# Order of the last batch's expert combines, shared-expert add and layer-norm statistics at the Vector engine's tail

A Trainium2 kernel in raw Bass, reviewed for correctness before it was run.

## The reference

~~~python
import numpy as np
import jax
import jax.numpy as jnp
def _softmax(x, axis=-1):
    return jax.nn.softmax(x, axis=axis)
def _gelu(x):
    return jax.nn.gelu(x, approximate=True)
def _silu(x):
    return jax.nn.silu(x)
def _sigmoid(x):
    return jax.nn.sigmoid(x)
def _layernorm(x, axis=-1, eps=1e-05):
    m = jnp.mean(x, axis=axis, keepdims=True)
    v = jnp.var(x, axis=axis, keepdims=True)
    return (x - m) / jnp.sqrt(v + eps)
def _scatter_add(tgt, idx, src, axis=0):
    return tgt.at[idx].add(src)
def _segment_sum(src, seg, n):
    return jax.ops.segment_sum(src, seg, n)
kernel_name = 'mk_seq_postln_d1_jaxref_r4_4b3da6'
def setup_inputs(seed: int=0):
    np.random.seed(seed)
    _w = jnp.asarray
    def _L0_attn_setup():
        import jax, jax.numpy as jnp
        import numpy as np
        EMBED = 256
        HEADS = 16
        HDIM = EMBED // HEADS
        B, S = (4, 1024)
        key = jax.random.key(seed)
        ks = jax.random.split(key, 11)
        scale = 1.0 / np.sqrt(EMBED)
        def lin(k):
            return jax.random.uniform(k, (EMBED, EMBED), jnp.float32, -scale, scale)
        def bias(k):
            return jax.random.uniform(k, (EMBED,), jnp.float32, -scale, scale)
        return {'x': jax.random.normal(ks[0], (B, S, EMBED), jnp.float32), 'Wq': lin(ks[1]), 'bq': bias(ks[2]), 'Wk': lin(ks[3]), 'bk': bias(ks[4]), 'Wv': lin(ks[5]), 'bv': bias(ks[6]), 'Wg': lin(ks[7]), 'bg': bias(ks[8]), 'Wo': lin(ks[9]), 'bo': bias(ks[10])}
    _L0_attn_in = _L0_attn_setup()
    def _L0_ffn_setup():
        import jax, jax.numpy as jnp
        import numpy as np
        from jax import lax
        DIM = 256
        N_EXPERTS = 16
        TOPK = 4
        N_GROUPS = 4
        TOPK_GROUPS = 2
        ROUTE_SCALE = 1.0
        INTER = 128
        SHARED_INTER = 2 * INTER
        def _gate(x, gate_w):
            T = x.shape[0]
            logits = x @ gate_w.T
            scores = jax.nn.softmax(logits.astype(jnp.float32), axis=-1)
            original_scores = scores
            g = scores.reshape(T, N_GROUPS, N_EXPERTS // N_GROUPS)
            group_scores = g.max(axis=-1)
            _, gidx = lax.top_k(group_scores, TOPK_GROUPS)
            gmask = jnp.zeros_like(group_scores).at[jnp.arange(T)[:, None], gidx].set(1.0)
            masked = (g * gmask[..., None]).reshape(T, N_EXPERTS)
            _, indices = lax.top_k(masked, TOPK)
            weights = jnp.take_along_axis(original_scores, indices, axis=1)
            weights = weights * ROUTE_SCALE
            return (weights.astype(x.dtype), indices)
        key = jax.random.key(seed)
        ks = jax.random.split(key, 8)
        s = lambda fan_in: 1.0 / np.sqrt(fan_in)
        return {'x': jax.random.normal(ks[0], (2, 256, DIM), dtype=jnp.float32), 'gate_w': jax.random.normal(ks[1], (N_EXPERTS, DIM), dtype=jnp.float32) * s(DIM), 'w1': jax.random.normal(ks[2], (N_EXPERTS, DIM, INTER), dtype=jnp.float32) * s(DIM), 'w2': jax.random.normal(ks[3], (N_EXPERTS, INTER, DIM), dtype=jnp.float32) * s(INTER), 'w3': jax.random.normal(ks[4], (N_EXPERTS, DIM, INTER), dtype=jnp.float32) * s(DIM), 'ws1': jax.random.normal(ks[5], (DIM, SHARED_INTER), dtype=jnp.float32) * s(DIM), 'ws2': jax.random.normal(ks[6], (SHARED_INTER, DIM), dtype=jnp.float32) * s(SHARED_INTER), 'ws3': jax.random.normal(ks[7], (DIM, SHARED_INTER), dtype=jnp.float32) * s(DIM)}
    _L0_ffn_in = _L0_ffn_setup()
    _d = {'L0_attn_x': _L0_attn_in['x'], 'L0_attn_Wq': _L0_attn_in['Wq'], 'L0_attn_bq': _L0_attn_in['bq'], 'L0_attn_Wk': _L0_attn_in['Wk'], 'L0_attn_bk': _L0_attn_in['bk'], 'L0_attn_Wv': _L0_attn_in['Wv'], 'L0_attn_bv': _L0_attn_in['bv'], 'L0_attn_Wg': _L0_attn_in['Wg'], 'L0_attn_bg': _L0_attn_in['bg'], 'L0_attn_Wo': _L0_attn_in['Wo'], 'L0_attn_bo': _L0_attn_in['bo'], 'L0_ffn_gate_w': _L0_ffn_in['gate_w'], 'L0_ffn_w1': _L0_ffn_in['w1'], 'L0_ffn_w2': _L0_ffn_in['w2'], 'L0_ffn_w3': _L0_ffn_in['w3'], 'L0_ffn_ws1': _L0_ffn_in['ws1'], 'L0_ffn_ws2': _L0_ffn_in['ws2'], 'L0_ffn_ws3': _L0_ffn_in['ws3']}
    _x0 = _d['L0_attn_x']
    _d['L0_attn_x'] = jax.random.normal(jax.random.fold_in(jax.random.key(seed), 1), (8, 512, 256), dtype=_x0.dtype)
    del _x0
    return _d
def reference(L0_attn_x, L0_attn_Wq, L0_attn_bq, L0_attn_Wk, L0_attn_bk, L0_attn_Wv, L0_attn_bv, L0_attn_Wg, L0_attn_bg, L0_attn_Wo, L0_attn_bo, L0_ffn_gate_w, L0_ffn_w1, L0_ffn_w2, L0_ffn_w3, L0_ffn_ws1, L0_ffn_ws2, L0_ffn_ws3):
    def _L0_attn_ref(x, Wq, bq, Wk, bk, Wv, bv, Wg, bg, Wo, bo):
        import jax, jax.numpy as jnp
        import numpy as np
        EMBED = 256
        HEADS = 16
        HDIM = EMBED // HEADS
        B, S = (4, 1024)
        b, s, _ = x.shape
        def split_heads(t):
            return t.reshape(b, s, HEADS, HDIM).transpose(0, 2, 1, 3)
        q = split_heads(x @ Wq + bq)
        k = split_heads(x @ Wk + bk)
        v = split_heads(x @ Wv + bv)
        q = jax.nn.elu(q) + 1.0
        k = jax.nn.elu(k) + 1.0
        kv = jnp.einsum('bhsd,bhse->bhde', k, v)
        attn = jnp.einsum('bhsd,bhde->bhse', q, kv)
        attn = attn.transpose(0, 2, 1, 3).reshape(b, s, EMBED)
        gate = jax.nn.sigmoid(x @ Wg + bg)
        out = gate * attn @ Wo + bo
        return out
    def _L0_ffn_ref(x, gate_w, w1, w2, w3, ws1, ws2, ws3):
        import jax, jax.numpy as jnp
        import numpy as np
        from jax import lax
        DIM = 256
        N_EXPERTS = 16
        TOPK = 4
        N_GROUPS = 4
        TOPK_GROUPS = 2
        ROUTE_SCALE = 1.0
        INTER = 128
        SHARED_INTER = 2 * INTER
        def _gate(x, gate_w):
            T = x.shape[0]
            logits = x @ gate_w.T
            scores = jax.nn.softmax(logits.astype(jnp.float32), axis=-1)
            original_scores = scores
            g = scores.reshape(T, N_GROUPS, N_EXPERTS // N_GROUPS)
            group_scores = g.max(axis=-1)
            _, gidx = lax.top_k(group_scores, TOPK_GROUPS)
            gmask = jnp.zeros_like(group_scores).at[jnp.arange(T)[:, None], gidx].set(1.0)
            masked = (g * gmask[..., None]).reshape(T, N_EXPERTS)
            _, indices = lax.top_k(masked, TOPK)
            weights = jnp.take_along_axis(original_scores, indices, axis=1)
            weights = weights * ROUTE_SCALE
            return (weights.astype(x.dtype), indices)
        shape = x.shape
        xt = x.reshape(-1, DIM)
        T = xt.shape[0]
        weights, indices = _gate(xt, gate_w)
        c = jnp.zeros((T, N_EXPERTS), dtype=xt.dtype)
        c = c.at[jnp.arange(T)[:, None], indices].add(weights)
        h1 = jnp.einsum('td,edi->tei', xt, w1)
        h3 = jnp.einsum('td,edi->tei', xt, w3)
        a = jax.nn.silu(h1) * h3
        y = jnp.einsum('tei,eid,te->td', a, w2, c)
        z = jax.nn.silu(xt @ ws1) * (xt @ ws3) @ ws2
        return (y + z).reshape(shape)
    x = L0_attn_x
    x = _layernorm(x + _L0_attn_ref(x, L0_attn_Wq, L0_attn_bq, L0_attn_Wk, L0_attn_bk, L0_attn_Wv, L0_attn_bv, L0_attn_Wg, L0_attn_bg, L0_attn_Wo, L0_attn_bo), axis=-1)
    x = _layernorm(x + _L0_ffn_ref(x, L0_ffn_gate_w, L0_ffn_w1, L0_ffn_w2, L0_ffn_w3, L0_ffn_ws1, L0_ffn_ws2, L0_ffn_ws3), axis=-1)
    return x
_drawn_inputs = setup_inputs
def setup_inputs(seed=0):
    import zlib
    import numpy as np
    out = dict(_drawn_inputs(seed))
    spreads = {}
    factors = {'L0_attn_bq': 5.237, 'L0_attn_bk': 6.473, 'L0_attn_bo': 64.0}
    for name, (base, spread) in spreads.items():
        noise = np.random.default_rng([zlib.crc32(name.encode()), seed]).standard_normal(out[name].shape)
        drawn = base * np.exp(spread * noise) if base else spread * noise
        out[name] = jnp.asarray(drawn.astype(out[name].dtype))
    for name, factor in factors.items():
        out[name] = (out[name] * factor).astype(out[name].dtype)
    return out
~~~

## The kernel before

This version passed the check below.

Parts that the change does not touch are left out, as marked.

~~~python
from contextlib import ExitStack
import concourse.bass as bass
from concourse import mybir
F32 = mybir.dt.float32
HI = mybir.dt.float16
LO = mybir.dt.bfloat16
U32 = mybir.dt.uint32
I32 = mybir.dt.int32
ALU = mybir.AluOpType
ACT = mybir.ActivationFunctionType
AX_X = mybir.AxisListType.X
P = 128
LN_EPS = 1e-5
HDIM = 16
GROUPS = 4
TOP_GROUPS = 2
TOP_K = 4
TAKEN = -1.0
FILLER = -2.0
GATING_STEPS = 16
GATE_SCALE = 64.0
SLOT_STEPS = 3
RANK_AT = 256
LIST_AT = 320
SUM_FROM = 3
GATHER_FROM = 21
GATHER_HEAD = 12
def attention_and_experts(nc: bass.Bass, x, Wq, bq, Wk, bk, Wv, bv, Wg, bg, Wo, bo,
                          gate_w, w1, w2, w3, ws1, ws2, ws3, plan_consts, out):
    NB, S, D = x.shape
    KC = D // P
    TT = S // P
    E, _, INTER = w1.shape
    SHARED = ws1.shape[1] // INTER
    NCH = SHARED + E
    PAIRS = NCH // 2
    NT = NB * TT
    PAIR = 2 * P
    MOST = NB * S // PAIR
    REGION = (MOST + 1) * PAIR
    SLOTS = PAIR + E * REGION
    NPAIR = NT * TOP_K // 2 + E
    CANDS = E * MOST // P
    RING = 4
    EARLY = NB - 1
    GROUPS_OF_PAIRS = NPAIR // RING
    FILLED = 16 * (1 + E)
    assert (P, KC, TT, E, INTER, SHARED) == (128, 2, 4, 16, 128, 2) and NPAIR == RING * GROUPS_OF_PAIRS
    assert NB == 8 and PAIRS == 9 and S == 512 and CANDS == 2 and GROUPS_OF_PAIRS == 2 * (NB + 2)
    def pairs_until(k):
        return TOP_K * P // PAIR * (k + 1) + E - 1
    W13 = 2 * KC * INTER
    WCOLS = W13 + D
    EG = E // GROUPS
    xs_dram = nc.dram_tensor("expert_in", (SLOTS, D), F32, kind="Internal").ap()
    ys_dram = nc.dram_tensor("expert_out", (NPAIR * PAIR, D), F32, kind="Internal").ap()
    with ExitStack() as ctx:
        def sb(name, shape, dt=F32):
            return ctx.enter_context(nc.sbuf_tensor(name, shape, dt))
        def bank(name):
            return ctx.enter_context(nc.psum_tensor(name, [P, 512], F32))
        def sem(name):
            return ctx.enter_context(nc.semaphore(name))
        x_all = sb("x_all", [P, NB, TT, D])
        x_in = sb("x_in", [P, TT, D])
        xT_hi = sb("xT_hi", [P, KC, NB, S], HI)
# ... lines 67 to 99 left out
        wait_pad = sb("wait_pad", [P, 1])
        bn = sb("bn", [P, TT, 6])
        mv = sb("mv", [P, TT, 2])
        var_eps = sb("var_eps", [P, TT])
# ... lines 104 to 117 left out
        g_sel = sb("g_sel", [P, TT, GROUPS])
        masked = sb("masked", [P, TT, E + 8 - TOP_K])
        top8 = sb("top8", [P, TT, 8])
        marked = sb("marked", [P, TT, E + 8 - TOP_K])
        sel_all = sb("sel_all", [P, NB, TT, E], HI)
        c_all = sb("c_all", [P, NB, TT, E])
# ... lines 124 to 146 left out
        slot8 = sb("slot8", [P, NB, TT, 8])
        slots = sb("slots", [P, NB, TT, TOP_K], U32)
        result_of = sb("result_of", [P, NB, TT, TOP_K], U32)
        c_of_slot = sb("c_of_slot", [P, NT, TOP_K])
        pair_chunk = sb("pair_chunk", [1, NPAIR, 1], I32)
        pair_row = sb("pair_row", [1, NPAIR, 1], I32)
# ... lines 153 to 161 left out
        ys = [buf[:, :, :].rearrange(flat)[:, i * 2 * D:(i + 1) * 2 * D].rearrange("p (t d) -> p t d", t=2)
              for buf in (k_exp, q_exp) for i in range(2)]
        y_got = [buf[:, :, :].rearrange(flat).rearrange("p (k d) -> p k d", k=TOP_K) for buf in (q_fm, gate)]
        y_got += [wa_flat[:, i * TOP_K * D:(i + 1) * TOP_K * D].rearrange("p (k d) -> p k d", k=TOP_K)
                  for i in range(2)]
        o_sb = gated[:, :, :].rearrange(flat).rearrange("p (t d) -> p t d", t=TT)
# ... lines 168 to 226 left out
        def stage_sources(m):
            if isinstance(m, int) and m == 0:
                return [(ws1[:, s * INTER:(s + 1) * INTER], ws3[:, s * INTER:(s + 1) * INTER],
                         ws2[s * INTER:(s + 1) * INTER, :]) for s in range(SHARED)]
# ... lines 231 to 235 left out
        def _(sp):
# ... lines 237 to 287 left out
            for b in range(NB):
                sp.wait_ge(dispatched[b], 16 * TT * TOP_K)
            sp.wait_ge(zero_filled, FILLED)
            sp.wait_ge(kv_summed, NB)
# ... lines 292 to 300 left out
        def _(pool):
# ... lines 302 to 333 left out
            def dispatch(some):
                for k, j in some:
                    b, t = k // TT, k % TT
                    if t == 0 and j == 0:
                        pool.wait_ge(slots_ready, b + 1)
                        pool.wait_ge(x1_ready, b + 1)
                    pool.indirect_dma_start(xs_dram, bass.IndirectOffsetOnAxis(ap=slots[:, b, t, j:j + 1], axis=0),
                                            x_all[:, b, t, :], None).then_inc(dispatched[b], 16)
            def product_done(step):
                if step % 2 == 0 or step < 4:
# ... lines 344 to 346 left out
            def gather(k):
# ... lines 348 to 351 left out
                if k >= RING:
                    pool.wait_ge(combined, TOP_K * (k - RING + 1))
                for j in range(TOP_K):
                    n = TOP_K * k + j
                    if n == GATHER_HEAD + TT * TOP_K * b and 0 < b:
                        rstd_of(NB + b - 1)
                    step = 2 * GATHER_FROM + n
                    if step < 2 * NPAIR:
                        product_done(step)
                    pool.indirect_dma_start(y_got[i][:, j, :], None, ys_dram[0:pairs_until(k) * PAIR, :],
                                            bass.IndirectOffsetOnAxis(ap=result_of[:, b, t, j:j + 1], axis=0)
                                            ).then_inc(y_gathered[i], 16)
            rows = [(k, j) for k in range(NT) for j in range(TOP_K)]
            for b in range(3):
                rstd_of(b)
# ... lines 367 to 372 left out
            for b in range(3, NB):
# ... lines 374 to 393 left out
                send_after(attended, KC * b + 2)
            for g in range(SHARED * EARLY):
                send_after(h1_ready, g + 1, 2)
                if g == 1:
                    rstd_of(NB - 1)
                else:
                    send_after(h3_ready, g + 1, 2)
                if g >= 4 and g % 2 == 1:
                    send_after(down_done, (g - 3) // 2, 1)
            dispatch(rows[sent:])
# ... lines 404 to 411 left out
        def _(act):
# ... lines 413 to 423 left out
            def normalize_x1(b):
                act.wait_ge(rstd_ready, b + 1)
                for t in range(TT):
                    last = act.activation(x_all[:, b, t, :], x_all[:, b, t, :], ACT.Identity, bias=shift[:, t:t + 1],
                                          scale=rstd[:, t:t + 1])
                last.then_inc(x1_ready, 1)
# ... lines 430 to 514 left out
            routing_exp(NB - 1)
            for g in range(3, SHARED * EARLY):
                shared(g)
            def xst_hi(g, r):
# ... lines 519 to 533 left out
            def final_norm(b, t):
                if t == 0:
                    act.wait_ge(rstd_ready, NB + b + 1)
                    if late(b, 1):
                        act.wait_ge(out_stored, 16 * b)
                last = act.activation(o_sb[:, t, :], x_all[:, b, t, :], ACT.Identity, bias=shift[:, t:t + 1],
                                      scale=rstd[:, t:t + 1])
                if t == TT - 1:
# ... lines 542 to 562 left out
            def two_groups(q, norm=None, store=None, last=False):
                for i in range(2 * RING):
                    pair(RING * q + i, i % RING, q + i // RING, not (last and i >= 2 * RING - 2))
                    if store is not None and i == 1:
                        store_out(store)
                    if norm is not None and i >= RING:
                        final_norm(norm, i - RING)
            act.wait_ge(k_ready, NB)
# ... lines 571 to 585 left out
            store_out(b)
            for g in range(SHARED * EARLY, SHARED * NB):
                shared(g)
            for n in range(b + 1, NB):
# ... lines 590 to 593 left out
        def _(dve):
# ... lines 595 to 611 left out
            def norm_moments(ln):
                dve.wait_ge(bn_ready, ln + 1)
                dve.memset(wait_pad[:, :], 0.0)
                for t in range(TT):
                    last = dve.bn_aggr(mv[:, t, :], bn[:, t, :])
                last.then_inc(mv_ready, 1)
            def x_plus_bias(b):
                dve.wait_ge(x_transposed, KC * (b + 1))
                dve.tensor_tensor(x_all[:, b, :, :], x_in[:, :, :],
                                  b_o[:, :].unsqueeze(1).to_broadcast([P, TT, D]), ALU.add).then_inc(x_biased, 1)
            def split_lo(m):
# ... lines 623 to 625 left out
            def residual(b, has_prev):
# ... lines 627 to 629 left out
                for h in range(2):
                    dve.wait_ge(wo_projected, 2 * b + h + 1)
                    dve.tensor_tensor(x_all[:, b, 2 * h:2 * h + 2, :],
                                      y_bank[h][:, :].rearrange("p (t d) -> p t d", t=2),
                                      x_all[:, b, 2 * h:2 * h + 2, :], ALU.add).then_inc(residual_ready, 1)
                    dve.wait_ge(residual_ready, 2 * b + h + 1)
                    for t in range(2 * h, 2 * h + 2):
                        last = dve.bn_stats(bn[:, t, :], x_all[:, b, t, :])
                last.then_inc(bn_ready, 1)
                norm_moments(b)
# ... lines 640 to 650 left out
            def routing_tail(b):
# ... lines 652 to 686 left out
                dve.wait_ge(gating_step, at + 14)
                dve.memset(top8[:, :, TOP_K:], FILLER).then_inc(gating_step, 1)
                dve.wait_ge(gating_step, at + 15)
                dve.memset(wait_pad[:, :], 0.0)
# ... lines 691 to 697 left out
            def assign_slots(b):
# ... lines 699 to 713 left out
                dve.wait_ge(slots_step, at + 3)
                dve.tensor_scalar(slots[:, b, :, :], slot8[:, b, :, 0:TOP_K], 1.0, None, ALU.subtract).then_inc(slots_ready, 1)
            def plan_pairs(part):
                if part == 0:
# ... lines 718 to 752 left out
            def place_results(part):
# ... lines 754 to 793 left out
                if part == 7 + MOST:
                    dve.wait_ge(place_step, 2 * MOST + 7)
                    dve.tensor_scalar(result_of[:, :, :, :].rearrange("p b t k -> p (b t) k"),
                                      slot8[:, :, :, 0:TOP_K].rearrange("p b t k -> p (b t) k"), float(PAIR + 1), None,
                                      ALU.subtract).then_inc(results_ready, 1)
            def weigh_slots(i, part):
                rows = slice(8 * i, 8 * (i + 1))
                by_slot = [P, 8, TOP_K, E]
                match = work[:, 0:8 * TOP_K * E].rearrange("p (t k e) -> p t k e", t=8, k=TOP_K)
                at = 2 * i
                if part == 0:
# ... lines 805 to 807 left out
                    dve.tensor_tensor(match, slot_of[:, :, :, :].rearrange("p b t e -> p (b t) e")[:, rows, :].unsqueeze(2).to_broadcast(by_slot),
                                      slot8[:, :, :, 0:TOP_K].rearrange("p b t k -> p (b t) k")[:, rows, :].unsqueeze(3).to_broadcast(by_slot),
                                      ALU.is_equal).then_inc(weight_step, 1)
                if part == 1:
# ... lines 812 to 815 left out
                    dve.wait_ge(weight_step, at + 2)
                    dve.tensor_reduce(c_of_slot[:, rows, :], match, AX_X, ALU.add).then_inc(c_of_slot_ready, 1)
            def batch(b, prev, prev2, nxt, early=None, late_split=None):
                if prev:
                    apply_gate(b - 1, prev2)
                if prev2:
                    routing_tail(b - 2)
                if prev:
                    residual(b - 1, prev2)
                if nxt:
                    xt_lo(b + 1)
                    x_plus_bias(b + 1)
                dve.wait_ge(kv_taken, TT * (b + 1))
                dve.scalar_tensor_tensor(kv[:, :, 0:D], k_exp[:, :, :], 1.0, kv[:, :, 0:D],
                                         ALU.min, ALU.add).then_inc(k_ready, 1)
                if early is not None:
                    split_lo(early)
                for c in range(KC):
                    dve.wait_ge(q_exp_ready, KC * b + c + 1)
                    dve.scalar_tensor_tensor(q_fm[:, c, :], q_exp[:, c, :], 1.0, q_fm[:, c, :],
                                             ALU.min, ALU.add).then_inc(q_ready, 1)
                if prev:
                    x1t_lo(b - 1)
                if not prev:
                    dve.wait_ge(gw_hi_ready, 1)
                    dve.scalar_tensor_tensor(gwT_lo, y_bank[0][:, 0:KC * E].rearrange("p (c e) -> p c e", c=KC), GATE_SCALE,
                                             gwT_hi, ALU.mult, ALU.subtract).then_inc(gw_lo_ready, 1)
                dve.wait_ge(kv_summed, b + 1)
                if prev:
                    dve.wait_ge(attended, KC * b)
                sums = kv_bank[0][:, :].rearrange("p (c n) -> p c n", c=KC)
                dve.tensor_tensor(kv_heads[:, :, :], sums[:, :, 0:P], head_mask[:, :, :], ALU.mult).then_inc(kv_masked, 1)
                dve.wait_ge(kv_masked, b + 1)
                for c in range(KC):
                    last = dve.scalar_tensor_tensor(kv_heads[:, c, :], bias_heads[:, c, :], sums[:, c, P:P + 1],
                                                    kv_heads[:, c, :], ALU.mult, ALU.add)
                last.then_inc(kv_heads_ready, 1)
                if prev:
                    routing_head(b - 1)
                if prev2:
                    assign_slots(b - 2)
                if late_split is not None:
                    split_lo(late_split)
            for c in range(KC):
                last = dve.memset(kv[:, :, D + c * (P + 1) + P:D + (c + 1) * (P + 1)], 1.0)
            dve.memset(ones[:, :], 1.0).then_inc(v_ones_ready, 1)
            xt_lo(0)
            def weights_lo(k):
                half = slice(2 * D * k, 2 * D * (k + 1))
                dve.wait_ge(wa_hi_ready, k + 1)
                dve.tensor_tensor(wa_lo[:, :, half], wa_stage[:, :, half], wa_hi[:, :, half],
                                  ALU.subtract).then_inc(wa_lo_ready, 1)
            weights_lo(0)
            dve.wait_ge(bk_hi_ready, 1)
            dve.tensor_tensor(bk_lo[:, :], b_kv[0:1, 0:D], bk_hi[:, :], ALU.subtract).then_inc(bk_lo_ready, 1)
            weights_lo(1)
            dve.wait_ge(small_loaded, 16 * 7)
            x_plus_bias(0)
            dve.wait_ge(const_ready, 6)
            dve.tensor_tensor(bias_heads[:, :, :], head_mask[:, :, :], b_kv[:, D:].rearrange("p (c n) -> p c n", c=KC),
                              ALU.mult).then_inc(bias_heads_ready, 1)
            def count_consts():
                dve.wait_ge(wa_lo_ready, 2)
                dve.memset(wa_flat[:, 0:2 * D], 0.0).then_inc(zeros_ready, 1)
                dve.tensor_copy(before[:, :], before_f).then_inc(count_consts_ready, 1)
                dve.tensor_copy(next_slot[:, 0, :], region_start).then_inc(prefixed, 1)
                dve.tensor_copy(cand_hi[:, :], cand_number).then_inc(count_consts_ready, 1)
                dve.memset(begun[:, :, 0:1], 0.0)
            batch(0, False, False, True, early=0)
            count_consts()
            batch(1, True, False, True, late_split=1)
            for b in range(2, 5):
                batch(b, True, True, True, early=2 * b - 2, late_split=2 * b - 1)
            batch(5, True, True, True, early=PAIRS - 1)
            batch(6, True, True, True)
            batch(7, True, True, False)
            apply_gate(NB - 1, True)
            def shared_hidden(g):
                dve.wait_ge(silu_ready, g + 1)
                dve.wait_ge(h3_ready, g + 1)
                if g > 0:
                    dve.wait_ge(a_lo_ready, g)
                dve.tensor_tensor(a_act, h_banks[g % 2][1][:, :], s_act, ALU.mult).then_inc(a_ready, 1)
                dve.wait_ge(a_hi_ready, g + 1)
                dve.tensor_tensor(a_lo[g % 4][:, :], a_act, a_hi[g % 4][:, :], ALU.subtract).then_inc(a_lo_ready, 1)
            def add_shared(n):
                dve.wait_ge(dispatched[n], 16 * TT * TOP_K)
                dve.wait_ge(down_done, n + 1)
                for h in range(2):
                    last = dve.tensor_tensor(x_all[:, n, 2 * h:2 * h + 2, :],
                                             y_bank[h][:, :].rearrange("p (t d) -> p t d", t=2),
                                             x_all[:, n, 2 * h:2 * h + 2, :], ALU.add)
                last.then_inc(shared_added, 1)
            shared_hidden(0)
            residual(NB - 1, True)
            shared_hidden(1)
            routing_tail(NB - 2)
            x1t_lo(NB - 1)
            shared_hidden(2)
            routing_head(NB - 1)
            assign_slots(NB - 2)
            shared_hidden(3)
            routing_tail(NB - 1)
            add_shared(0)
            shared_hidden(4)
            assign_slots(NB - 1)
            plan_pairs(0)
            plan_pairs(1)
            shared_hidden(5)
            add_shared(1)
            plan_pairs(2)
            plan_pairs(3)
            shared_hidden(6)
            plan_pairs(4)
            shared_hidden(7)
            add_shared(2)
            placed = 0
            for n in range(4, EARLY):
                for g in range(SHARED * n, SHARED * (n + 1)):
                    shared_hidden(g)
                    for part in range(placed, placed + 3):
                        place_results(part)
                    placed += 3
                add_shared(n - 1)
            add_shared(EARLY - 1)
            dve.wait_ge(shared_added, EARLY)
            def xst_lo(g, r):
                dve.wait_ge(xst_hi_ready, g + 1)
                dve.tensor_tensor(xsT_lo[r][:, :, :], t_bank[r % 2][:, :].rearrange("p (c n) -> p c n", c=KC),
                                  xsT_hi[r][:, :, :], ALU.subtract).then_inc(xst_lo_ready, 1)
            def pair(g, r, ahead=True, add=(), parts=()):
                if ahead:
                    xst_lo(g + 2, (r + 2) % RING)
                dve.wait_ge(pair_silu_ready, g + 1)
                if late(g, 1):
                    dve.wait_ge(at_lo_ready, g)
                dve.tensor_tensor(a_pair, h_banks[r % 2][0][:, 2 * P:], s_pair, ALU.mult).then_inc(pair_a_ready, 1)
                if add:
                    combine(*add[0])
                for part in parts:
                    part[0](*part[1:])
                dve.wait_ge(at_hi_ready, g + 1)
                dve.tensor_tensor(aT_lo[r % 2][:, :], a_pair, aT_hi[r % 2][:, :], ALU.subtract).then_inc(at_lo_ready, 1)
                if add:
                    combine(*add[1])
            def combine(b, t, j):
                if j == 0:
                    dve.wait_ge(y_gathered[t], 16 * TOP_K * (b + 1))
                if late(b, 1) or t > 0 or j > 0:
                    dve.wait_ge(combined, TOP_K * (TT * b + t) + j)
                weight = c_of_slot[:, TT * b + t, j:j + 1]
                dve.scalar_tensor_tensor(x_all[:, b, t, :], y_got[t][:, j, :], weight, x_all[:, b, t, :],
                                         ALU.mult, ALU.add).then_inc(combined, 1)
                if j == TOP_K - 1:
                    dve.wait_ge(combined, TOP_K * (TT * b + t + 1))
                    dve.memset(wait_pad[:, :], 0.0)
                    last = dve.bn_stats(bn[:, t, :], x_all[:, b, t, :])
                    if t == TT - 1:
                        last.then_inc(bn_ready, 1)
                        if late(b, 1):
                            dve.wait_ge(rstd_ready, NB + b)
                        norm_moments(NB + b)
            def two_groups(q, b=None, parts=(), last=False):
                for i in range(2 * RING):
                    add = [(b, i // 2, 2 * (i % 2) + j) for j in range(2)] if b is not None else ()
                    pair(RING * q + i, i % RING, not (last and i >= 2 * RING - 2), add,
                         parts[i] if i < len(parts) else ())
            places = [[(place_results, k)] for k in range(placed, 8 + MOST)]
            weighs = [(weigh_slots, i, k) for i in range(NB // 2) for k in range(3)]
            parts = places + [weighs[i:i + 1] for i in range(len(weighs))]
            xst_lo(0, 0)
            xst_lo(1, 1)
            for i in range(SUM_FROM):
                two_groups(2 * i, parts=parts[8 * i:8 * i + 8])
            dve.wait_ge(c_of_slot_ready, NB // 2)
            two_groups(2 * SUM_FROM, 0)
            with dve.Fori(1, NPAIR // 8 - SUM_FROM - 1) as b:
                two_groups(2 * (SUM_FROM + b), b)
            summed = NPAIR // 8 - SUM_FROM
            two_groups(GROUPS_OF_PAIRS - 2, summed - 1, last=True)
            for g in range(SHARED * EARLY, SHARED * NB):
                shared_hidden(g)
            add_shared(EARLY)
            dve.wait_ge(shared_added, NB)
            for b in range(summed, NB):
                for t in range(TT):
                    for j in range(TOP_K):
                        combine(b, t, j)
        @block.tensor
        def _(pe):
            def product(dst, sta_hi, sta_lo, mov_hi, mov_lo, start, stop):
                pe.matmul(dst, sta_hi, mov_hi, start=start, stop=False)
                pe.matmul(dst, sta_hi, mov_lo, start=False, stop=False)
                return pe.matmul(dst, sta_lo, mov_hi, start=False, stop=stop)
            def transpose_x(src, done):
                for c in range(KC):
                    for t in range(TT):
                        last = pe.transpose(t_bank[c][:, t * P:(t + 1) * P], src[:, t, c * P:(c + 1) * P],
                                            ident[:, :])
                    last.then_inc(done, 1)
            def project_kv(b, t):
                if not (isinstance(b, int) and b == 0) or t >= 2:
                    pe.wait_ge(kv_taken, TT * b + t - 1)
                if not (isinstance(b, int) and b == 0) and t == 0:
                    pe.wait_ge(kv_heads_ready, b)
                tok = slice(t * P, (t + 1) * P)
                for c in range(KC):
                    if c == KC - 1:
                        pe.matmul(kv_bank[t % 2][:, 0:D], ones[0:1, :], bk_hi[:, :], start=False, stop=False)
                        pe.matmul(kv_bank[t % 2][:, 0:D], ones[0:1, :], bk_lo[:, :], start=False, stop=False)
                    last = product(kv_bank[t % 2][:, :], xT_hi[:, c, b, tok], xT_lo[:, c, b, tok],
                                   wa_hi[:, c, 0:2 * D], wa_lo[:, c, 0:2 * D], c == 0, c == KC - 1)
                last.then_inc(kv_projected, 1)
            def project_features(b, m, col, done):
                cols = slice(col + m * P, col + (m + 1) * P)
                for c in range(KC):
                    last = product(qg_bank[m][:, :], wa_hi[:, c, cols], wa_lo[:, c, cols],
                                   xT_hi[:, c, b, :], xT_lo[:, c, b, :], c == 0, c == KC - 1)
                last.then_inc(done, 1)
            def project_out(b):
                for h in range(2):
                    pe.wait_ge(gated_ready, KC * (b + 1))
                    for t in range(2 * h, 2 * h + 2):
                        for c in range(KC):
                            last = pe.matmul(y_bank[h][:, (t % 2) * D:(t % 2 + 1) * D],
                                             gated[:, c, t * P:(t + 1) * P], wo_sb[:, c, :],
                                             start=c == 0, stop=c == KC - 1)
                    last.then_inc(wo_projected, 1)
            def sum_kv(b):
                pe.wait_ge(k_ready, b + 1)
                for c in range(KC):
                    for t in range(TT):
                        last = pe.matmul(kv_bank[0][:, c * D:c * D + P + 1], kv[:, t, c * P:(c + 1) * P],
                                         kv[:, t, D + c * (P + 1):D + (c + 1) * (P + 1)], start=t == 0, stop=t == TT - 1)
                last.then_inc(kv_summed, 1)
            def attend(b):
                pe.wait_ge(kv_heads_ready, b + 1)
                pe.wait_ge(q_ready, KC * (b + 1))
                for c in range(KC):
                    pe.matmul(y_bank[c][:, :], kv_heads[:, c, :], q_fm[:, c, :], start=True,
                              stop=True).then_inc(attended, 1)
            def route(b):
                for t in range(TT):
                    dst = t_bank[1][:, 2 * t * E:2 * (t + 1) * E]
                    for c in range(KC):
                        hi, lo = xT_hi[:, c, b, t * P:(t + 1) * P], xT_lo[:, c, b, t * P:(t + 1) * P]
                        pe.matmul(dst, hi, gwT_both[:, c, :], start=c == 0, stop=False)
                        last = pe.matmul(dst, lo, gwT_both[:, c, :], start=False, stop=c == KC - 1)
                last.then_inc(logits_ready, 1)
            def count_tokens(b):
                pe.wait_ge(c_ready, b + 1)
                counts = t_bank[1][:, 2 * TT * E:4 * TT * E].rearrange("p (t e) -> p t e", e=E)
                chosen = sel_all[:, b, :, :]
                pe.matmul(counts[:, 0:TT, :], before[:, :], chosen, start=True, stop=False)
                for u in range(TT - 1):
                    pe.matmul(counts[:, u + 1:TT, :], ones[:, :],
                              chosen[:, u:u + 1, :].to_broadcast([P, TT - 1 - u, E]), start=False, stop=u == TT - 2)
                for u in range(TT):
                    last = pe.matmul(counts[:, TT + u:, :], ones[:, :],
                                     chosen[:, u:u + 1, :].to_broadcast([P, TT - u, E]), start=u == 0, stop=u == TT - 1)
                last.then_inc(counted, 1)
            def rank_candidates():
                pe.wait_ge(begun_ready, 1)
                rank = t_bank[1][:, RANK_AT:RANK_AT + CANDS * NT].rearrange("p (k b) -> p k b", k=CANDS)
                pe.matmul(rank, before[:, :], first_in[:, :, :], start=True, stop=False)
                for k in range(CANDS):
                    pe.matmul(rank, ones[:, :], begun[:, k:k + 1, 0:NT].to_broadcast([P, CANDS, NT]), start=False, stop=False)
                pe.matmul(rank[:, 1, :], ones[:, :], first_in[:, 0, :], start=False, stop=True).then_inc(ranked, 1)
            def list_pairs():
                pe.wait_ge(cand_at_ready, 1)
                for k in range(CANDS):
                    pe.matmul(t_bank[1][0:1, LIST_AT:LIST_AT + NPAIR], cand_hi[:, CANDS:], cand_at[:, k, :],
                              start=k == 0, stop=k == CANDS - 1)
                for k in range(CANDS):
                    pe.matmul(t_bank[1][0:1, LIST_AT + NPAIR:LIST_AT + 2 * NPAIR], cand_hi[:, k:k + 1], cand_at[:, k, :],
                              start=k == 0, stop=k == CANDS - 1)
                for k in range(CANDS):
                    last = pe.matmul(t_bank[0][:, k * P:(k + 1) * P], ones[:, :], pos_diag[:, k, :], start=True, stop=True)
                last.then_inc(listed, 1)
            def transpose_gates():
                pe.wait_ge(small_loaded, 16 * 7)
                for c in range(KC):
                    last = pe.transpose(y_bank[0][:, c * E:(c + 1) * E], gw_sb[:, c * P:(c + 1) * P], ident[0:E, 0:E])
                last.then_inc(gw_transposed, 1)
            def batch(b, prev, prev2, nxt):
                pe.wait_ge(xt_lo_ready, KC * (b + 1))
                project_kv(b, 0)
                project_kv(b, 1)
                if prev:
                    project_out(b - 1)
                project_kv(b, 2)
                project_kv(b, 3)
                if not prev:
                    transpose_gates()
                    pe.wait_ge(wa_lo_ready, 2)
                if nxt:
                    pe.wait_ge(x_loaded, 16 * (b + 2))
                if prev2:
                    pe.wait_ge(x1t_lo_ready, KC * (b - 1))
                    pe.wait_ge(gating_step, GATING_STEPS * (b - 2) + 1)
                    pe.wait_ge(prefixed, b - 1)
                if nxt:
                    transpose_x(x_in, x_transposed)
                if prev:
                    pe.wait_ge(gate_ready, KC * b)
                project_features(b, 0, 2 * D, q_projected)
                project_features(b, 1, 2 * D, q_projected)
                if nxt:
                    pe.wait_ge(xt_lo_ready, KC * (b + 2))
                if prev:
                    pe.wait_ge(x1_ready, b)
                    transpose_x(x_all[:, b - 1, :, :], x1_transposed)
                pe.wait_ge(q_exp_ready, KC * b + 1)
                project_features(b, 0, 3 * D, g_projected)
                sum_kv(b)
                pe.wait_ge(q_exp_ready, KC * b + 2)
                project_features(b, 1, 3 * D, g_projected)
                if prev:
                    pe.wait_ge(x1t_lo_ready, KC * b)
                    if prev2:
                        if isinstance(b, int) and b == 2:
                            pe.wait_ge(count_consts_ready, 2)
                        count_tokens(b - 2)
                    route(b - 1)
                    pe.wait_ge(residual_ready, 2 * b)
                else:
                    pe.wait_ge(gw_lo_ready, 1)
                attend(b)
            pe.wait_ge(const_ready, 6)
            pe.wait_ge(x_loaded, 16)
            transpose_x(x_in, x_transposed)
            pe.wait_ge(wa_lo_ready, 1)
            pe.wait_ge(bk_lo_ready, 1)
# ... lines 1149 to 1187 left out
            pe.wait_ge(prefixed, NB - 1)
            transpose_x(x_all[:, NB - 1, :, :], x1_transposed)
            up(3, 1, 1)
            pe.wait_ge(x1t_lo_ready, KC * NB)
# ... lines 1192 to 1204 left out
            down(2)
            for n in range(4, EARLY):
                up(SHARED * n, n, 0)
                up(SHARED * n + 1, n, 1)
                down(n - 1)
            down(EARLY - 1)
            def transpose_xs(g, r, use):
                pe.wait_ge(xs_loaded[r], 16 * use)
# ... lines 1213 to 1242 left out
            def two_groups(q, last=False):
                chunks = [chunk_of(RING * q)]
                for i in range(2 * RING):
                    g, r = RING * q + i, i % RING
                    pe.wait_ge(xst_lo_ready, g + 1)
                    if not (last and i >= 2 * RING - 2):
                        transpose_xs(g + 2, (r + 2) % RING, q + 1 + (i + 2) // RING)
                    up_pair(g, r, chunks[i])
# ... lines 1251 to 1260 left out
            transpose_xs(1, 1, 1)
            pe.wait_ge(a_ready, SHARED * EARLY)
            pe.wait_ge(shared_added, EARLY)
            two_groups(0)
            with pe.Fori(1, GROUPS_OF_PAIRS // 2 - 1) as q2:
                two_groups(2 * q2)
            chunks = two_groups(GROUPS_OF_PAIRS - 2, last=True)
            pe.wait_ge(pair_a_ready, NPAIR - 1)
            up(SHARED * EARLY, EARLY, 0)
            for i in range(2):
                down_pair(NPAIR - 2 + i, RING - 2 + i, chunks[i])
            pe.wait_ge(pair_a_ready, NPAIR)
            up(SHARED * EARLY + 1, EARLY, 1)
            pe.wait_ge(ys_copied, NPAIR)
            for n in range(EARLY + 1, NB):
                up(SHARED * n, n, 0)
                up(SHARED * n + 1, n, 1)
                down(n - 1)
            down(NB - 1)
_INS = ["L0_attn_x", "L0_attn_Wq", "L0_attn_bq", "L0_attn_Wk", "L0_attn_bk", "L0_attn_Wv", "L0_attn_bv",
        "L0_attn_Wg", "L0_attn_bg", "L0_attn_Wo", "L0_attn_bo", "L0_ffn_gate_w", "L0_ffn_w1", "L0_ffn_w2",
        "L0_ffn_w3", "L0_ffn_ws1", "L0_ffn_ws2", "L0_ffn_ws3"]
def _plan_constants(np, batches, pairs_of_batch, experts):
    most, pairs = batches * pairs_of_batch // TOP_K, batches * pairs_of_batch + experts
    blocks = most + 1
    cand = np.arange(P)
# ... lines 1287 to 1296 left out
def kernel(**inputs):
# ... lines 1298 to 1303 left out
    experts = inputs["L0_ffn_gate_w"].shape[0]
    sources = dict(inputs, plan_consts=_plan_constants(_np, batches, tokens * TOP_K // (2 * P), experts))
    for name in _INS + ["plan_consts"]:
        a = _np.ascontiguousarray(sources[name])
        arrays[f"in_{name}"] = a
        args.append(nc.dram_tensor(f"in_{name}", a.shape, mybir.dt.from_np(a.dtype), kind="ExternalInput").ap())
    shape = arrays["in_L0_attn_x"].shape
    args.append(nc.dram_tensor("out_0", shape, F32, kind="ExternalOutput").ap())
# ... lines 1312 to 1315 left out
~~~

## The change

At the end of the kernel, the Vector engine waits for the shared experts' down projection of batch 7 before it adds any routed expert rows of that batch. The change uses that wait. The eight combines of token tiles 0 and 1 run first with their statistics switched off, then the shared result is added to all four tiles. After that, `bn_stats` runs for tiles 0 and 1, and tiles 2 and 3 are combined with statistics as before. The sum is the same apart from the order of its terms.

~~~diff
--- before.py
+++ after.py
@@ -957,17 +957,17 @@
                 dve.wait_ge(at_hi_ready, g + 1)
                 dve.tensor_tensor(aT_lo[r % 2][:, :], a_pair, aT_hi[r % 2][:, :], ALU.subtract).then_inc(at_lo_ready, 1)
                 if add:
                     combine(*add[1])
-            def combine(b, t, j):
+            def combine(b, t, j, stats=True):
                 if j == 0:
                     dve.wait_ge(y_gathered[t], 16 * TOP_K * (b + 1))
                 if late(b, 1) or t > 0 or j > 0:
                     dve.wait_ge(combined, TOP_K * (TT * b + t) + j)
                 weight = c_of_slot[:, TT * b + t, j:j + 1]
                 dve.scalar_tensor_tensor(x_all[:, b, t, :], y_got[t][:, j, :], weight, x_all[:, b, t, :],
                                          ALU.mult, ALU.add).then_inc(combined, 1)
-                if j == TOP_K - 1:
+                if j == TOP_K - 1 and stats:
                     dve.wait_ge(combined, TOP_K * (TT * b + t + 1))
                     dve.memset(wait_pad[:, :], 0.0)
                     last = dve.bn_stats(bn[:, t, :], x_all[:, b, t, :])
                     if t == TT - 1:
@@ -994,14 +994,18 @@
             summed = NPAIR // 8 - SUM_FROM
             two_groups(GROUPS_OF_PAIRS - 2, summed - 1, last=True)
             for g in range(SHARED * EARLY, SHARED * NB):
                 shared_hidden(g)
+            for t in range(2):
+                for j in range(TOP_K):
+                    combine(EARLY, t, j, stats=False)
             add_shared(EARLY)
             dve.wait_ge(shared_added, NB)
-            for b in range(summed, NB):
-                for t in range(TT):
-                    for j in range(TOP_K):
-                        combine(b, t, j)
+            for t in range(2):
+                dve.bn_stats(bn[:, t, :], x_all[:, EARLY, t, :])
+            for t in range(2, TT):
+                for j in range(TOP_K):
+                    combine(EARLY, t, j)
         @block.tensor
         def _(pe):
             def product(dst, sta_hi, sta_lo, mov_hi, mov_lo, start, stop):
                 pe.matmul(dst, sta_hi, mov_hi, start=start, stop=False)
~~~

## The check

The check is the build for the chip, then a run in the instruction-level simulator with its race detector on. The run must end, and the outputs must be finite and agree with the reference within bounds. The ways it can end:

A. it passes
B. a data race: two accesses to the same memory (SBUF, PSUM or DRAM) that nothing orders, a PSUM bank conflict among them
C. a semaphore race: a wait that different increments can meet, or an increment or clear that is not ordered with a wait and can change what the wait sees
D. deadlock or hang: instructions wait on each other for ever, whether the build finds the cycle, the simulator stops, or the run times out
E. NaN or inf turns up in an output or on the way
F. wrong values: finite, but they differ from the reference by more than the check allows
G. a read of memory that was never written or still holds another tile's data, or an access out of bounds
H. the build refuses the kernel: no space, an operand or instruction that the hardware rules do not allow, or a check of the builder such as low-precision accumulation
I. the chip stops the program with an error

## The review, before the run

**Constants.** NB = 8, TT = 4, NT = 32, TOP_K = 4, NPAIR = 64 + 16 = 80, EARLY = 7. `summed = NPAIR // 8 - SUM_FROM` = 10 - 3 = 7, so the old loop `range(summed, NB)` was batch 7 only. Replacing `b` by `EARLY` drops no batch.

**x_all[:, 7, 0:2, :], same-engine order (highest risk).**
- The early combines are read-modify-writes. `combine(7, 0, 0)` waits for `combined` >= 112, and each later one waits for the count of its predecessor.
- The last, `combine(7, 1, 3)`, waits for 119 and raises the count to 120 when it completes. Nothing waits for 120 before the next reader.
- With `stats=False` the branch holding `dve.wait_ge(combined, TOP_K * (TT * b + t + 1))` is skipped.
- `add_shared(EARLY)` comes next. Its waits are `dispatched[7]` >= 256 and `down_done` >= 8.
- `dispatched[7]` was met long before. `down_done` comes from PE's `down(NB - 1)`, fed by `shared_hidden(14)` and `shared_hidden(15)`, which DVE issues before these combines. The visible PE tail waits on `pair_a_ready` and `ys_copied`, never on `combined`. Neither wait covers the last combine.
- The h = 0 add then reads and rewrites `x_all[:, 7, 0:2, :]`, which includes tile 1 just written by that combine. This is a read-after-write and a write-after-write with only program order between them.
- The Trainium skill's VectorE page says that DVE's drain does not make a same-engine read-after-write safe, and that a following op can read the writer's tail stale.
- The kernel treats the rule as binding everywhere else: `dve.wait_ge(kv_masked, b + 1)`, `dve.wait_ge(residual_ready, ...)`, the `combined` chain itself, and `dve.wait_ge(shared_added, NB)`.
- The old order had that last wait between the add and the combines. The new order reverses the pair and has no matching wait. A `dve.wait_ge(combined, TOP_K * (TT * EARLY + 2))` before the add would close it.

**x_all batch 7 against the dispatch DMAs.** The combines now write before the explicit wait on `dispatched[7]`. They are still ordered: SP waits for every `dispatched[b]` before the expert path, and `y_gathered` for batch 7 follows that path through the products. Safe.

**bn_stats of tiles 0 and 1.** Both shared adds finish before it, by `dve.wait_ge(shared_added, NB)`. Safe.

**bn reuse.** `bn_aggr` of norm 14 read `bn` earlier. The wait for 113 in the second combine implies a later, in-order DVE instruction has completed. `bn_ready` is still raised once, at t = 3, after all four tiles. The `rstd_ready` wait before `mv` is overwritten is kept. Safe.

**Counts.** `combined` still ends at 128, in the same (t, j) order. `combine(7, 2, 0)` waits for 120. The pool's largest wait is 4 * (31 - 4 + 1) = 112. `shared_added` ends at 8. No increment is lost or doubled.

**Deadlock.** The early combines wait for `y_gathered[0]` and `y_gathered[1]` >= 512, from gathers k = 28 and 29. These need pair products, whose DVE parts come before the tail. The visible waits do not make them depend on `add_shared(7)`. PE's `down(7)` needs nothing from the combines. No cycle found.

**PSUM.** `add_shared` reads `y_bank` after `down_done` >= 8, as before. Combines touch only SBUF. Nothing new.

**Shapes, initialisation, numerics.** The `bn_stats` operands match those in `combine`, and every tile is written before it is read. Reordering fp32 additions is harmless.

**Least trusted place.** The boundary between `combine(EARLY, 1, 3, stats=False)` and the h = 0 add in `add_shared(EARLY)`. The version passes only if the detector takes DVE program order as enough, and the kernel's many self-waits argue against that.

A 15%, B 78%, C 1%, D 2%, E 0%, F 2%, G 1%, H 1%, I 0%.

Forecast: B.

## The result

The version failed with a data race.

~~~text
RaceCondition: Single-core race (core 0)
READ(x_all) without proper synchronization with prior op WRITE(x_all) which is DVE instruction #1092, but this READ is only synchronized with DVE instructions through #1091.
Prior Instruction I-4975 : DVE TensorScalarPtr wait:S[combined]>=119 out=[dt.float32@x_all_set+7424:[[8192, 128], [1, 256]]] in=[dt.float32@gate_set+768:[[1024, 128], [1, 256]], dt.float32@c_of_slot_set+119:[[128, 128], [1, 1]], dt.float32@x_all_set+7424:[[8192, 128], [1, 256]]] op0=AluOpType.mult reverse0=False op1=AluOpType.add reverse1=False apply_transpose=False is_tensor_scalar_addr=False is_scalar_tensor_tensor=True is_tensor_tensor_scan=False negate_second_output=False  update:S[combined]++1
Current Instruction I-4978 : DVE TensorTensor wait:S[down_done]>=8 out=[dt.float32@x_all_set+7168:[[8192, 128], [1, 512]]] in=[dt.float32@y0_set:[[512, 128], [1, 512]], dt.float32@x_all_set+7168:[[8192, 128], [1, 512]]] op=AluOpType.add 
~~~

## The repair

A later version passed the same check. Against the failing version:

~~~diff
--- before.py
+++ after.py
@@ -992,18 +992,19 @@
             with dve.Fori(1, NPAIR // 8 - SUM_FROM - 1) as b:
                 two_groups(2 * (SUM_FROM + b), b)
             summed = NPAIR // 8 - SUM_FROM
             two_groups(GROUPS_OF_PAIRS - 2, summed - 1, last=True)
             for g in range(SHARED * EARLY, SHARED * NB):
                 shared_hidden(g)
             for t in range(2):
                 for j in range(TOP_K):
                     combine(EARLY, t, j, stats=False)
+            dve.wait_ge(combined, TOP_K * (TT * EARLY + 2))
             add_shared(EARLY)
             dve.wait_ge(shared_added, NB)
             for t in range(2):
                 dve.bn_stats(bn[:, t, :], x_all[:, EARLY, t, :])
             for t in range(2, TT):
                 for j in range(TOP_K):
                     combine(EARLY, t, j)
         @block.tensor
         def _(pe):
~~~

## Why

**The fault.** The change moves eight combines of batch 7 in front of `add_shared(EARLY)`, with `stats=False`. Nothing then orders the eighth combine before the shared add.

**The arithmetic.** `x_all` is `[P, NB, TT, D]`, so one partition's row holds 8 * 4 * 256 = 8192 elements.
- Batch 7 starts at 7 * 1024 = 7168, and its tile 1 at 7424.
- The prior instruction, I-4975, writes `x_all_set+7424` over 256 elements.
- It reads `c_of_slot_set+119`, which is (4 * 7 + 1) * 4 + 3, and waits for `S[combined]>=119`. It is therefore `combine(7, 1, 3, stats=False)`.
- The current instruction, I-4978, reads and writes `x_all_set+7168` over 512 elements, with `y0_set` as its other input. It is the h = 0 add of `add_shared(EARLY)`. Elements 7424 to 7679 belong to both.

**The order of events.** Each of these combines raises `combined` by one and waits for the previous count. The wait for 119 proves that the seventh early combine is done, and everything earlier on DVE with it. That is the tool's "only synchronized with DVE instructions through #1091".

The eighth combine, #1092, raises the count to 120. In the normal path the next wait is `dve.wait_ge(combined, TOP_K * (TT * b + t + 1))`, but it sits inside the branch that `stats=False` skips. The next wait for 120 in the new code is at `combine(EARLY, 2, 0)`, after the add.

The add's own waits are `dispatched[n]` and `down_done`. The first counts DMAs and the second counts PE work; neither says anything about the eighth combine. In the old order the shared add came first, and `dve.wait_ge(shared_added, NB)` separated it from the combines.

**The repair.** `dve.wait_ge(combined, TOP_K * (TT * EARLY + 2))` is a wait for 4 * 30 = 120. In the printed code only combines raise `combined`, in a chain that ends here at 120, so the count is reached only when the eighth has completed. The wait orders a real producer before a real consumer, for both the read and the overwrite. It is a cure and not a way of silencing the check.

It adds no cycle, because all 120 increments come from earlier DVE instructions. It is the only line that differs between the failing and the passing version.

**Not part of the fault.** The kept `dve.wait_ge(shared_added, NB)` already covers the separated `bn_stats` of tiles 0 and 1. The h = 1 add touches tiles 2 and 3, which no early combine writes. The passing version keeps the new order of terms, so that order is within the bounds.

**Not settled.** The failing run stopped at the race, so its output values are not shown. The report names the read; the write-after-write on the same elements follows from the operands and is not reported separately.

## On a chip

The order is missing on the chip too: the Trainium skill's page "VectorE: DVE Perf Modes" says that the drain does not make a same-engine read-after-write safe, and reports measured stale reads of a writer's last columns when no semaphore stands between. Harm here is possible but not shown, because the add passes through tile 0's 256 columns before it reaches tile 1 and may also have stalled on `down_done`; either could let the write land first, and nothing guarantees it.

## The review in hindsight

The review was right in both the letter and the place. The deciding step was to count `combined` to its last value and look for a waiter: "The last, `combine(7, 1, 3)`, waits for 119 and raises the count to 120 when it completes. Nothing waits for 120 before the next reader." It then checked that `dispatched[7]` and `down_done` do not depend on that combine.

It also saw that `stats=False` removes a wait along with the statistics. The wait it proposed is the one that the repair adds. The tool's two instructions are the pair it named as least trusted.

No real flaw stands out. The remaining doubt, whether the detector takes DVE program order as enough, was settled sensibly by the kernel's own many self-waits.

## What to carry to other kernels

When a flag or a reordering skips a branch, list the semaphore waits inside that branch and find who relied on them. In a chain where each step waits for the count before it, the last step is not covered by the chain; name the instruction that waits for the final count before the next reader. A wait on another engine's semaphore does not order two Vector instructions unless that engine's work depends on the first one, and program order alone does not make the first one's write safe to read. When producer and consumer swap places, the wait that stood between them no longer covers the pair; check for one on the new producer.
